# A change to a kernel

A Trainium2 kernel in raw Bass. Each change is traced through the code before it is run; then its result is given, and at the end why.

## The inputs

From the reference program:

~~~python
kernel_name = 'mk_vit_tower_d2_tok_img256_r4_c4d653'
~~~

The reference program's inputs, by name, type and shape:

~~~text
x: float32 [128, 1, 64, 64]
L0_tok_W: float32 [7, 64]
L0_tok_b: float32 [64]
L0_attn_Wk: float32 [64, 64]
L0_attn_bk: float32 [64]
L0_attn_Wq: float32 [64, 64]
L0_attn_bq: float32 [64]
L0_attn_Wv: float32 [64, 64]
L0_attn_bv: float32 [64]
L0_attn_Wr: float32 [64, 64]
L0_attn_br: float32 [64]
L0_ffn_gate_w: float32 [64, 16]
L0_ffn_gate_b: float32 [16]
L0_ffn_w1: float32 [16, 64, 128]
L0_ffn_w2: float32 [16, 64, 128]
L0_ffn_w3: float32 [16, 128, 64]
L1_attn_wqv_w: float32 [1536, 64]
L1_attn_wqv_b: float32 [1536]
L1_attn_wk: float32 [8, 64]
L1_attn_fanin_w: float32 [64, 64]
L1_attn_fanin_b: float32 [64]
L1_ffn_route_id: int32 [64]
L1_ffn_Wi: float32 [128, 64]
L1_ffn_bi: float32 [128]
L1_ffn_Wr: float32 [2, 16, 128, 128]
L1_ffn_br: float32 [2, 16, 128]
L1_ffn_Ws: float32 [2, 1, 128, 128]
L1_ffn_bs: float32 [2, 1, 128]
L1_ffn_Wo: float32 [64, 128]
L1_ffn_bo: float32 [64]
~~~

## The kernel

This version passes the check below. Parts that the changes do not touch are left out, as marked.

~~~python
from contextlib import ExitStack
import numpy as np
import concourse.bass as bass
from concourse import mybir
F32 = mybir.dt.float32
F16 = mybir.dt.float16
I32 = mybir.dt.int32
ALU = mybir.AluOpType
ACT = mybir.ActivationFunctionType
AX = mybir.AxisListType
P = 128
IMGS = 128
S = 64
D = 64
PAIRS = IMGS // 2
HEADS = 8
EXPERTS = 16
HID = 128
EPS = 1e-5
# ... lines 20 to 27 stand in the diff
KA = 96
QK = HEADS * D
def haar_rows(n):
    lo, hi = np.zeros((n // 2, n)), np.zeros((n // 2, n))
    for k in range(n // 2):
        lo[k, 2 * k] = lo[k, 2 * k + 1] = hi[k, 2 * k] = np.sqrt(0.5)
        hi[k, 2 * k + 1] = -np.sqrt(0.5)
    return lo, hi
def resize_rows(n, to=8):
    scale = n / to
    centre = (np.arange(to) + 0.5) * scale - 0.5
    w = np.maximum(0.0, 1.0 - np.abs(centre[:, None] - np.arange(n)[None, :]) / scale)
    return w / w.sum(1, keepdims=True)
def wavelet_operators():
    l1, h1 = haar_rows(64)
    l2, h2 = haar_rows(32)
    return np.stack([resize_rows(16) @ l2 @ l1, resize_rows(16) @ h2 @ l1, resize_rows(32) @ l1, resize_rows(32) @ h1])
MAPS = [(0, 0), (1, 0), (0, 1), (1, 1), (3, 2), (2, 3), (3, 3)]
def constants():
    ops = wavelet_operators()
    rows = np.zeros((2, 64, 4, 2, 8))
    for b in range(2):
        rows[b, :, :, b, :] = ops.transpose(2, 0, 1)
    cols = np.zeros((7, 2, 8, 2, 64))
    for m, (row, col) in enumerate(MAPS):
        cols[m, row % 2, :, row // 2] = ops[col]
    pick = np.zeros((4, 32, 8, 32, 4))
    for g in range(8):
        for x in range(4):
            for y in range(32):
                pick[0, 8 * x + g, g, y, x] = 1.0
                pick[1, 8 * x + g, g, y, x] = 1.0 / LO_SCALE
                pick[2, y, g, y, x] = -1.0
                pick[3, y, g, y, x] = -1.0 / LO_SCALE
    row_of = np.zeros((4, 32, 2, 4, 2))
    for m in range(4):
        for b in range(2):
            for a in range(2):
                row_of[m, 2 * b + a, b, m, a] = 1.0
    same_head = np.kron(np.eye(16), np.ones((8, 8)))
    rank = np.broadcast_to(EXPERTS - np.arange(EXPERTS), (P, EXPERTS))
    return {
        "c_rows": rows.reshape(P, 64).astype(np.float32),
        "c_cols": cols.reshape(7, 2 * 8 * P).astype(np.float32),
        "c_pick": pick.reshape(P, 8 * P).astype(np.float16),
        "c_row": row_of.reshape(P, 2 * HEADS).astype(np.float32),
        "c_head": same_head.astype(np.float32),
        "c_ident": np.eye(P, dtype=np.float32),
        "c_rank": np.ascontiguousarray(rank).astype(np.float32),
    }
def build(nc, a, out, scratch):
    with ExitStack() as ctx:
        def sb(name, shape, dt=F32):
# ... lines 81 to 102 left out
        absd0 = sb("absd0", [P, NA * 1024])
# ... lines 104 to 110 left out
        absd1 = sb("absd1", [P, NA * 1024])
# ... lines 112 to 139 left out
        xTq = sb("xTq", [KA, P])
        qk = sb("qk", [P, 2, 2, QK], F16)
        blocks = sb("blocks", [P, 2, 2, 2, QK], F16)
# ... lines 143 to 186 left out
        absd = [t[:, 0:NP * 1024].rearrange("p (n w) -> p n w", w=D) for t in (absd0, absd1)]
        abse = [t[:, NP * 1024:NA * 1024].rearrange("p (m n) -> p m n", m=4) for t in (absd0, absd1)]
# ... lines 189 to 201 left out
        X = {n: sem("d_" + n) for n in (
            "xs", "wk_in", "consts", "xT_ps", "xT_sb", "xTq", "q_ps", "k_ps", "qlo_ps", "klo_ps", "half", "tb0", "tb1",
            "diffD", "diffA", "red", "abs", "tree", "pooled", "e_ps", "esum", "et_ps", "etaken", "spread0", "spread1", "exp", "zr", "attk", "attq_ps", "attq",
# ... lines 205 to 292 left out
        def _(sp):
# ... lines 294 to 298 left out
            for b in range(2):
                at = slice(64 * b, 64 * b + 64)
                sp.dma_start(wk_bd[at, at], a["wk0_t"]).then_inc(attn_in, 16)
                sp.dma_start(wqv_bd[at, 0, at], a["wq0_t"]).then_inc(attn_in, 16)
                sp.dma_start(wqv_bd[at, 1, at], a["wv0_t"]).then_inc(attn_in, 16)
                sp.dma_start(wr_bd[at, at], a["wr0_t"]).then_inc(attn_in, 16)
                sp.dma_start(bk2[at, :], a["L0_attn_bk"].unsqueeze(1)).then_inc(attn_in, 16)
                sp.dma_start(br2[at, :], a["L0_attn_br"].unsqueeze(1)).then_inc(attn_in, 16)
                sp.dma_start(bqv[:, 0, b, :], a["L0_attn_bq"].partition_broadcast(P)).then_inc(attn_in, 16)
                sp.dma_start(bqv[:, 1, b, :], a["L0_attn_bv"].partition_broadcast(P)).then_inc(attn_in, 16)
            rows = scratch.rearrange("(u m c) d -> u m (c d)", u=8, m=P)
            for u in range(8):
                sp.wait_ge(tok_sb, u + 1)
                sp.dma_start(rows[u], tok_rows[:, u, :]).then_inc(tok_out, 16)
            sp.wait_ge(tok_out, 16 * 8)
            sp.dma_start(h[:], scratch.rearrange("(n m) d -> m n d", m=P)).then_inc(h_in, 16)
            sp.wait_ge(rowed_ps, 4)
            for n, w in enumerate(("L0_ffn_w1", "L0_ffn_w2")):
                for b in range(2):
                    sp.dma_start(w12_f[64 * b:64 * b + 64, n, :, :], a[w].rearrange("e d n -> d e n")).then_inc(w12_in, 16)
            sp.wait_ge(pads, PADS)
            sp.dma_start(w3[:], a["L0_ffn_w3"].rearrange("e n o -> n e o")).then_inc(moe_in, 16)
            sp.dma_start(gate[0:D, :], a["L0_ffn_gate_w"]).then_inc(moe_in, 16)
            sp.dma_start(gate[D:D + 1, :], a["L0_ffn_gate_b"].unsqueeze(0)).then_inc(moe_in, 16)
            sp.dma_start(rank[:], a["c_rank"]).then_inc(moe_in, 16)
            sp.dma_start(row_of[:], a["c_row"]).then_inc(l1_in, 16)
            sp.dma_start(pick[:].rearrange("p a b -> p (a b)"), a["c_pick"]).then_inc(moe_in, 16)
            sp.dma_start(wqv[0:D, :], a["wqv_t"]).then_inc(l1_in, 16)
            sp.dma_start(wqv[D:D + 1, :], a["L1_attn_wqv_b"].unsqueeze(0)).then_inc(l1_in, 16)
            sp.dma_start(fan[0:D, :], a["fanin_t"]).then_inc(l1_in, 16)
            sp.dma_start(fan[D:D + 1, :], a["L1_attn_fanin_b"].unsqueeze(0)).then_inc(l1_in, 16)
            sp.dma_start(route[:], a["L1_ffn_route_id"].unsqueeze(0)).then_inc(l1_in, 16)
            sp.dma_start(wi[0:D, :], a["wi_t"]).then_inc(mlp_in, 16)
            sp.dma_start(wi[D:D + 1, :], a["L1_ffn_bi"].unsqueeze(0)).then_inc(mlp_in, 16)
            sp.wait_ge(w12_ready, 2)
            sp.dma_start(wc, a["wrb_t"]).then_inc(mlp_in, 16)
            sp.dma_start(ws[:], a["wsb_t"]).then_inc(mlp_in, 16)
            sp.dma_start(wo[:], a["wo_t"]).then_inc(mlp_in, 16)
            sp.dma_start(bo[:], a["L1_ffn_bo"].partition_broadcast(P)).then_inc(mlp_in, 16)
            def spread_gates(g, b, first):
                sp.wait_ge(C["gT"], g + 1)
                for k in range(8):
                    if not (first and k < 4):
                        sp.wait_ge(C["yw"], 8 * g + k - 3)
                    sp.dma_start(gB[0:64, k % 4, :],
                                 gT[2 * k:P:EXPERTS, b, :].unsqueeze(1).to_broadcast([8, 8, 512])).then_inc(C[f"gb{k % 4}"], 16)
            for b in range(2):
                spread_gates(b, b, b == 0)
            with sp.Fori(1, G4 // 2) as i:
                for b in range(2):
                    spread_gates(2 * i + b, b, False)
            sp.wait_ge(C["sum"], G4)
            sp.wait_ge(xn_ready[2], 1)
            sp.dma_start(wk_b, a["L1_attn_wk"].partition_broadcast(D)).then_inc(X["wk_in"], 16)
            def fill_blocks(p, b, first):
                if not first:
                    sp.wait_ge(X["diffD"], ND * (2 * (p - 1) + b + 1))
                for kind in range(2):
                    for part in range(2):
                        if b == 0:
                            sp.wait_ge(X["half"], 4 * p + 2 * kind + part + 1)
                        for half in range(2):
                            src = qk[64 * b + 32 * half:64 * b + 32 * half + 32, kind, part, :]
                            to = slice(64 * kind + 32 * part, 64 * kind + 32 * part + 32)
                            dst = blocks[to, b, :, half, :] if kind == 0 else blocks[to, b, half, :, :]
                            sp.dma_start(dst, src.unsqueeze(1).to_broadcast([32, 2, QK])).then_inc(X[f"tb{b}"], 16)
            def spread(p, odd, b, j, first):
                if j == 0:
                    sp.wait_ge(X["red"], ND * (2 * p + b) + 8)
                else:
                    sp.wait_ge(X["red"], ND * (2 * p + b + 1))
                    sp.wait_ge(X["pooled"], 2 * p + b + 1)
                    sp.wait_ge(X["etaken"], p + 1)
                if not first:
                    sp.wait_ge(X["exp"], p)
                sp.dma_start(attn[64 * b + 32 * j:64 * b + 32 * j + 32, 0:S, :].rearrange("p s h -> p (s h)"),
                             score[:, odd, b, P * j:P * j + P]).then_inc(X[f"spread{b}"], 16)
            def load_pair(at):
                sp.dma_start(xs1[:, 0:D].unsqueeze(1), xn[:, at, :]).then_inc(X["xs"], 16)
            def pair(q, odd, at, following):
                fill_blocks(q, 1, at == 0)
                if at >= 1:
                    for j in range(2):
                        for b in range(2):
                            spread(q - 1, 1 - odd, b, j, at == 1)
                fill_blocks(q + 1, 0, False)
                load_pair(following)
            load_pair(slice(0, 1))
            fill_blocks(0, 0, True)
            load_pair(slice(1, 2))
            for q in range(4):
                pair(q, q % 2, q, slice(q + 2, q + 3))
            with sp.Fori(2, PAIRS // 2) as i:
                for odd in range(2):
                    pair(2 * i + odd, odd, 4, bass.ds(2 * i + odd + 2, 1))
            for j in range(2):
                for b in range(2):
                    spread(PAIRS - 1, 1, b, j, False)
            sp.wait_ge(X["tb0"], FILL * (PAIRS + 1))
            sp.wait_ge(X["xs"], 16 * (PAIRS + 2))
            for g in range(G4):
                sp.wait_ge(M["fin"], g + 1)
                sp.dma_start(out.rearrange("(p b) s d -> (b s) p d", b=2)[:, 4 * g:4 * g + 4, :],
                             h[:, 4 * g:4 * g + 4, :]).then_inc(M["out"], 16)
            sp.wait_ge(M["out"], 16 * G4)
        @block.tensor
        def _(pe):
            pe.wait_ge(tok_in, 16 * 4)
            for o in range(2):
                for c in range(8):
                    mm = pe.matmul(ps[6 + o][:, 64 * c:64 * c + 64], c_cols[:, o, c, :], tok_w[:], start=True, stop=True)
                mm.then_inc(mapw_ps, 1)
            def rows_of(u):
# ... lines 412 to 581 left out
                pe.transpose(ps[7][:, 0:P], xs1[:], ident[:]).then_inc(X["xT_ps"], 1)
            def queries(p, at):
                pe.wait_ge(X["xTq"], 2 * p + 2)
                if at >= 1:
                    pe.wait_ge(X["vf"], p - 1)
                pe.matmul(ps[6], xTq[:], wqv[:, 0:QK], start=True, stop=True).then_inc(X["q_ps"], 1)
            def keys(p, odd):
                pe.wait_ge(X["half"], 4 * p + 2)
                pe.matmul(ps[6], xT1[:, odd, :], wk_diag[:].rearrange("p h d -> p (h d)"), start=True, stop=True).then_inc(X["k_ps"], 1)
            def low(p, odd, kind):
                pe.wait_ge(X["half"], 4 * p + 2 * kind + 1)
                pe.matmul(ps[6], neg_eye[:], qk[:, kind, 0, :], start=False, stop=True, skip_group_check=True).then_inc(X["klo_ps" if kind else "qlo_ps"], 1)
            def values_b(p, odd, at):
                pe.wait_ge(X["half"], 4 * (p + 2))
                if at >= 3:
                    pe.wait_ge(X["attq"], p - 1)
                pe.matmul(ps[6], xT1[:, odd, :], wqv[:, 2 * QK:3 * QK], start=True, stop=True).then_inc(X["vb_ps"], 1)
            def values_f(p, odd):
                pe.wait_ge(X["vb"], p + 1)
                for image in range(2):
                    for half in range(2):
                        w = wqv[:, QK:2 * QK].rearrange("k (n o d) -> k n o d", o=2, d=D)[:, :, half, :]
                        mm = pe.matmul(ps[6][64 * half:64 * half + 64, 256 * image:256 * image + 256],
                                       xT1[:, odd, 64 * image:64 * image + 64], w, start=True, stop=True)
                mm.then_inc(X["vf_ps"], 1)
            def turn_attn(p):
                pe.wait_ge(X["attk"], p + 1)
                pe.wait_ge(X["half"], 4 * (p + 4))
                for n in range(4):
                    mm = pe.transpose(ps[6][:, P * n:P * n + P], attk[:, 2 * n:2 * n + 2, :].rearrange("p h s -> p (h s)"), ident[:])
                mm.then_inc(X["attq_ps"], 1)
            def attend(p, odd, part):
                if part == 0:
                    pe.wait_ge(X["etaken"], p + 2)
                    pe.wait_ge(X["attq"], p + 1)
                    pe.wait_ge(X["xTq"], 2 * p + 8)
                attend_part(p, odd, part)
            def attend_part(p, odd, part):
                if part == 0:
                    for n in range(4):
                        for image in range(2):
                            at = slice(64 * image, 64 * image + 64)
                            pe.matmul(ps[7][at, P:P + D], attq[:, n, at], vf[:, odd, image, n, :], start=(n == 0), stop=False)
                    return
                for n in range(4 * part - 4, 4 * part):
                    for image in range(2):
                        at = slice(64 * image, 64 * image + 64)
                        mm = pe.matmul(ps[7][at, P:P + D], attk[at, n, :], vb[at, odd, n, :], start=False, stop=(n == HEADS - 1))
                if part == 2:
                    mm.then_inc(X["o_ps"], 1)
            def turn_y(p):
                pe.wait_ge(X["y"], p + 1)
                pe.transpose(ps[7][:, 256:256 + P], osb[:, 1, :, :].rearrange("p a d -> p (a d)"), ident[:]).then_inc(X["yT_ps"], 1)
# ... lines 635 to 641 stand in the diff
                for m in range(4):
                    for b in range(2):
                        mm = pe.matmul(ps[7][32 * m:32 * m + 32, 0:2 * P], pair_ones[:, b, :], abse[b][:, m, :],
                                       start=(b == 0), stop=(b == 1))
                mm.then_inc(X["e_ps"], 1)
            def turn_e(p):
                pe.wait_ge(X["esum"], p + 1)
                for g in range(2):
                    mm = pe.matmul(ps[7][:, 256 + 16 * g:272 + 16 * g], esum[:, P * g:P * g + P], row_of[:], start=True, stop=True)
                mm.then_inc(X["et_ps"], 1)
            def image(q, b, at, extra):
# ... lines 653 to 659 stand in the diff
                        unit, bank, done = 2 * d, 2 * (d % 2), "diffD"
                        d += 1
                    else:
                        for n in range(2):
                            if not (at == 0 and b == 0 and u == 0):
                                pe.wait_ge(X["abs"], 2 * NA * s + 2 * u + n - 1)
                            if path == "A":
                                unit = 2 * (ND + u) + n
                                mm = pe.matmul(ps[4 + n], pick[:, unit % 8, :], blocks[:, b, unit // 16, unit // 8 % 2, :],
                                               start=True, stop=True)
                            else:
                                for m in range(2):
                                    mm = pe.matmul(ps[4 + n][:, 256 * m:256 * m + 256],
                                                   blocks[:, b, 1, 1, P * (2 * n + m):P * (2 * n + m) + P],
                                                   pick[:, 6:8, :].rearrange("p a b -> p (a b)"), start=True, stop=True)
                            mm.then_inc(X["diffA"], 1)
                        u += 1
                        extra(b, k)
                        continue
                    for n in range(2):
                        mm = pe.matmul(ps[bank + n], pick[:, unit % 8 + n, :], blocks[:, b, unit // 16, unit // 8 % 2, :],
                                       start=True, stop=True)
                    mm.then_inc(X[done], 1)
                    extra(b, k)
# ... lines 684 to 717 stand in the diff
            queries(0, 0)
            low(0, 0, 0)
            keys(0, 0)
            low(0, 0, 1)
            for q in range(4):
                pair(q, q % 2, q)
            with pe.Fori(2, PAIRS // 2) as i:
                for odd in range(2):
                    pair(2 * i + odd, odd, 4)
            last = PAIRS - 1
            values_b(last, 1, 4)
            turn_y(last - 2)
# ... lines 730 to 736 stand in the diff
                pe.wait_ge(X["attk"], p + 1)
                pe.wait_ge(X["vf"], PAIRS)
                for n in range(4):
                    mm = pe.transpose(ps[6][:, P * n:P * n + P], attk[:, 2 * n:2 * n + 2, :].rearrange("p h s -> p (h s)"), ident[:])
                mm.then_inc(X["attq_ps"], 1)
            def last_attend(p, odd):
                pe.wait_ge(X["sum"], p)
                pe.wait_ge(X["attq"], p + 1)
                for part in range(3):
                    attend_part(p, odd, part)
            def mlp_turn(g):
                pe.wait_ge(xn_ready[3], g // PARTS + 1)
                if g:
                    pe.wait_ge(M["xT"], g)
                for j in range(4):
                    m = 1 if j else 2
                    mm = pe.transpose(ps[0][0:D * m, P * j:P * j + P],
                                      xn[:, 4 * g + j:4 * g + j + m, :].rearrange("p n d -> p (n d)"), ident[:])
                mm.then_inc(M["xT_ps"], 1)
            def mlp_first(g):
                pe.wait_ge(M["xT"], g + 1)
                if g:
                    pe.wait_ge(M["h0"], g)
                pe.matmul(ps[1], wi[:], xT5[:, g % 2, :], start=True, stop=True).then_inc(M["h0_ps"], 1)
            def mlp_layer(g, l):
                pe.wait_ge(M[f"h{l}"], (1, 4)[l] * (g + 1))
                pe.wait_ge(M["selp"], g + 1)
                pe.wait_ge(M["seld"], g + 1)
                if g:
                    pe.wait_ge(M[f"h{l + 1}"], 4 * g)
                for j in range(4):
                    mm = pe.matmul(ps[2 + l][:, P * j:P * j + P], wsel[g % 3][:, l, j, 0:HID],
                                   hm[:, l, g % 2, P * j:P * j + P], start=True, stop=True)
                mm.then_inc(M[f"h{l + 1}_ps"], 1)
            def mlp_out(g):
                pe.wait_ge(M["h2"], 4 * (g + 1))
                if g:
                    pe.wait_ge(M["fin"], g)
                for j in range(4):
                    mm = pe.matmul(ps[4][:, D * j:D * j + D], hm[:, 2, g % 2, P * j:P * j + P], wo[:], start=True, stop=True)
                mm.then_inc(M["o_ps"], 1)
            last_turn(last - 1)
            last_attend(last - 1, 0)
            turn_y(last - 1)
            fan_in(last - 1)
            last_turn(last)
            pe.wait_ge(mlp_in, MLP_IN)
            for i in range(G4 + 4):
                if i < G4:
                    mlp_turn(i)
                if 1 <= i < G4 + 1:
                    mlp_first(i - 1)
                if 2 <= i < G4 + 2:
# ... lines 790 to 801 left out
        def _(act):
# ... lines 803 to 900 left out
            def prepare_x(p, odd):
                act.wait_ge(X["xT_ps"], p + 1)
                nc.scalar.copy(xT1[0:D, odd, :], ps[7][0:D, 0:P]).then_inc(X["xT_sb"], 1)
                for image in range(2):
                    at = slice(64 * image, 64 * image + 64)
                    nc.scalar.copy(xTq[0:D, at].rearrange("d (i x t) -> d x i t", i=2, x=4),
                                   ps[7][0:D, at].rearrange("d (x i t) -> d x i t", x=4, i=2)).then_inc(X["xTq"], 1)
            def high_q(p, first):
                act.wait_ge(X["q_ps"], p + 1)
                if not first:
                    act.wait_ge(X["tb0"], FILL * p)
                    act.wait_ge(X["tb1"], FILL * p)
                nc.scalar.activation(qk[:, 0, 0, :], ps[6], ACT.Copy, scale=1.0 / LO_SCALE).then_inc(X["half"], 1)
            def high_k(p):
                act.wait_ge(X["k_ps"], p + 1)
                nc.scalar.activation(qk[:, 1, 0, :], ps[6], ACT.Copy, scale=1.0 / LO_SCALE).then_inc(X["half"], 1)
            def low(p, kind):
                act.wait_ge(X["klo_ps" if kind else "qlo_ps"], p + 1)
                nc.scalar.copy(qk[:, kind, 1, :], ps[6]).then_inc(X["half"], 1)
            def values_b(p, odd, first):
                act.wait_ge(X["vb_ps"], p + 1)
                if not first:
                    act.wait_ge(X["o_ps"], p - 1)
                nc.scalar.copy(vb[:, odd].rearrange("p h d -> p (h d)"), ps[6]).then_inc(X["vb"], 1)
            def values_f(p, odd):
                act.wait_ge(X["vf_ps"], p + 1)
                nc.scalar.copy(vf[:, odd].rearrange("p i n d -> p (i n d)"), ps[6]).then_inc(X["vf"], 1)
            def absolute(s, odd, u, q, first):
                for n in range(2):
                    act.wait_ge(X["diffA"], 2 * NA * s + 2 * u + n + 1)
                    if u == 0 and n == 0 and not first:
                        act.wait_ge(X["pooled"], s - 1)
                    if u == NP and n == 0 and not first:
                        act.wait_ge(X["e_ps"], q)
                    if u < NP:
                        nc.scalar.activation(absd[odd][:, 16 * u + 8 * n:16 * u + 8 * n + 8, :],
                                             ps[4 + n].rearrange("p (h w) -> p h w", w=D), ACT.Abs).then_inc(X["abs"], 1)
                    else:
                        nc.scalar.activation(abse[odd][:, 2 * n:2 * n + 2, :].rearrange("p m n -> p (m n)"), ps[4 + n],
                                             ACT.Abs).then_inc(X["abs"], 1)
            def copy_e(p):
                act.wait_ge(X["e_ps"], p + 1)
                act.wait_ge(X["et_ps"], p)
                nc.scalar.copy(esum[:], ps[7][:, 0:2 * P]).then_inc(X["esum"], 1)
            def take_e(p, odd, at):
                act.wait_ge(X["et_ps"], p + 1)
                if at >= 2:
                    for b in range(2):
                        act.wait_ge(X[f"spread{b}"], SPREAD * (p - 1))
                nc.scalar.copy(score[:, odd, :, 240:256].rearrange("p b (g h) -> p g b h", g=2),
                               ps[7][:, 256:288].rearrange("p (g b h) -> p g b h", g=2, b=2)).then_inc(X["etaken"], 1)
            def exponentials(p, part, first):
                if part == 0:
                    act.wait_ge(X["spread0"], SPREAD * (p + 1))
                    act.wait_ge(X["spread1"], SPREAD * (p + 1))
                    if not first:
                        act.wait_ge(X["attk"], p)
                        act.wait_ge(X["zr"], p)
                for n in range(2 * part, 2 * part + 2):
                    op = nc.scalar.activation(expd[:, n, :], attn[:, :, n], ACT.Exp, scale=-(float(D) ** -0.5),
                                              accum_out=zst[:, 0, n:n + 1])
                if part == 3:
                    op.then_inc(X["exp"], 1)
            def turned_attn(p):
                act.wait_ge(X["attq_ps"], p + 1)
                nc.scalar.copy(attq[:].rearrange("p a b -> p (a b)"), ps[6]).then_inc(X["attq"], 1)
            def gate_o(p):
                act.wait_ge(X["o_ps"], p + 1)
                nc.scalar.activation(osb[:, 0, 0, :], ps[7][:, P:P + D], ACT.Tanh, scale=0.851).then_inc(X["tanh"], 1)
            def turned_y(p):
                act.wait_ge(X["yT_ps"], p + 1)
# ... lines 972 to 1017 stand in the diff
            low(0, 0)
            high_k(0)
            low(0, 1)
            for q in range(4):
                pair(q, q % 2, q)
            with act.Fori(2, PAIRS // 2) as i:
                for odd in range(2):
                    pair(2 * i + odd, odd, 4)
            last = PAIRS - 1
            values_b(last, 1, False)
            turned_y(last - 2)
            values_f(last, 1)
            copy_e(last)
            take_e(last, 1, 4)
            def root(c):
                act.wait_ge(ln_step[3], 11 * c + 6)
                at = slice(PAIRS // PARTS * c, PAIRS // PARTS * (c + 1))
                nc.scalar.activation(stat[:, 3, at], stat[:, 2, at], ACT.Sqrt).then_inc(ln_sd[3], 1)
            def mlp_turned(g):
                act.wait_ge(M["xT_ps"], g + 1)
                nc.scalar.copy(xT5[0:D, g % 2, :], ps[0][0:D, :]).then_inc(M["xT"], 1)
            def mlp_first(g):
                act.wait_ge(M["h0_ps"], g + 1)
                nc.scalar.activation(hm[:, 0, g % 2, :], ps[1], ACT.Relu).then_inc(M["h0"], 1)
            def mlp_layer(g, l):
                act.wait_ge(M[f"h{l + 1}_ps"], g + 1)
                if l and g >= 2:
                    act.wait_ge(M["o_ps"], g - 1)
                for j in range(4):
                    nc.scalar.activation(hm[:, l + 1, g % 2, P * j:P * j + P], ps[2 + l][:, P * j:P * j + P], ACT.Relu,
                                         bias=wsel[g % 3][:, l, j, HID:HID + 1]).then_inc(M[f"h{l + 1}"], 1)
            turned_attn(last - 1)
            gate_o(last - 1)
            turned_y(last - 1)
            for part in range(4):
                exponentials(last, part, False)
            root(0)
            turned_attn(last)
            for i in range(G4 + 3):
                if i % 4 == 2 and i // 4 + 1 < PARTS:
                    root(i // 4 + 1)
                if i < G4:
                    mlp_turned(i)
                if 1 <= i < G4 + 1:
                    mlp_first(i - 1)
                if 2 <= i < G4 + 2:
                    mlp_layer(i - 2, 0)
                if i >= 3:
                    mlp_layer(i - 3, 1)
                if i == 0:
                    gate_o(last)
                if i == 1:
                    turned_y(last)
        @block.vector
        def _(dve):
# ... lines 1073 to 1078 left out
            for t in (xT4[D:KA, :], xT1[D:KA], xTq[D:KA, :], yT[D:KA, :], gate[D:KA, :], wqv[D:KA, :], fan[D:KA, :], wi[D:KA, :], xT5[D:KA]):
                dve.memset(t, 0.0).then_inc(pads, 1)
            dve.wait_ge(pads, 14)
            for t in (xT4[D:D + 1, :], xT1[D:D + 1], xTq[D:D + 1, :], yT[D:D + 1, :], xT5[D:D + 1]):
# ... lines 1083 to 1242 left out
                    if not (at == 0 and k == 0):
                        weigh(g if k else g - 1, b if k else 1 - b, (k - 1) % 8, at if k else at - 1)
                    if k == 0:
                        low_x(g + 1, 1 - b)
                    if k == 2:
                        gates = gating(g + 1, 1 - b)
                        next(gates)
                    if k == 3 and at >= 1:
                        add_up(g - 1, last)
                    if k == 7:
                        for _ in gates:
                            pass
            low_x(0, 0)
            for _ in gating(0, 0):
                pass
            for b in range(2):
                moe_group(b, b, slice(4 * b - 4, 4 * b), b)
            with dve.Fori(1, G4 // 2) as i:
                for b in range(2):
                    moe_group(2 * i + b, b, bass.ds(8 * i + 4 * b - 4, 4), 2)
            weigh(G4 - 1, 1, 7, 2)
            add_up(G4 - 1, slice(4 * G4 - 4, 4 * G4))
            dve.wait_ge(C["sum"], G4)
            layernorm_dve(dve, 2)
            dve.memset(wk_diag[D:KA], 0.0)
            dve.tensor_scalar(neg_eye[:], ident[:], -LO_SCALE, None, ALU.mult).then_inc(X["consts"], 1)
            dve.wait_ge(l1_in, L1_IN)
            dve.tensor_scalar(wqv[:, 0:QK], wqv[:, 0:QK], LO_SCALE, None, ALU.mult).then_inc(X["consts"], 1)
            dve.wait_ge(X["wk_in"], 16)
            dve.scalar_tensor_tensor(out=wk_diag[0:D], in0=wk_b, scalar=LO_SCALE,
                                     in1=ident[0:D, 0:D].unsqueeze(1).to_broadcast([D, HEADS, D]),
                                     op0=ALU.mult, op1=ALU.mult).then_inc(X["consts"], 1)
            def reciprocals(p):
                dve.wait_ge(X["exp"], p + 1)
                dve.wait_ge(X["attk"], p)
                dve.reciprocal(zst[:, 1, :], zst[:, 0, :]).then_inc(X["zr"], 1)
            def gated(p):
                dve.wait_ge(X["tanh"], p + 1)
                dve.wait_ge(X["o_ps"], p + 1)
                dve.scalar_tensor_tensor(out=osb[:, 1, 0, :], in0=osb[:, 0, 0, :], scalar=1.0, in1=ps[7][:, P:P + D],
                                         op0=ALU.add, op1=ALU.mult).then_inc(X["y"], 1)
            def finish(p, slot):
                dve.wait_ge(X["fan_ps"], p + 1)
                dve.tensor_tensor(h[:, slot, :], ps[7][:, 192:256].unsqueeze(1), h[:, slot, :], ALU.add).then_inc(X["sum"], 1)
            def reduce(s, odd, b, d):
                dve.wait_ge(X["diffD"], ND * s + d + 1)
                bank = 2 * (d % 2)
                dve.tensor_reduce(score[:, odd, b, 16 * d:16 * d + 16],
                                  pp[:, bank:bank + 2, :].rearrange("p n (h w) -> p (n h) w", w=D), AX.X, ALU.add,
                                  apply_absolute_value=True).then_inc(X["red"], 1)
            def pair(q, odd, slot, at):
                for b in range(2):
                    if at >= 2:
# ... lines 1296 to 1305 stand in the diff
            for q in range(4):
                pair(q, q % 2, slice(q - 3, q - 2), q)
            with dve.Fori(2, PAIRS // 2) as i:
                for odd in range(2):
                    pair(2 * i + odd, odd, bass.ds(2 * i + odd - 3, 1), 4)
            last = PAIRS - 1
            reciprocals(last - 1)
            finish(last - 2, slice(last - 2, last - 1))
            dve.wait_ge(X["pooled"], 2 * last + 1)
            dve.wait_ge(X["abs"], 2 * NA * (2 * last + 1) + 2 * NP)
            dve.tensor_reduce(score[:, 1, 1, 16 * ND:16 * ND + 16 * NP], absd[1], AX.X, ALU.add).then_inc(X["pooled"], 1)
            def add_output(g):
                dve.wait_ge(M["o_ps"], g + 1)
                dve.wait_ge(M["hb"], g // PARTS + 1)
                hg = h[:, 4 * g:4 * g + 4, :]
                dve.tensor_tensor(hg, ps[4][:, 0:4 * D].rearrange("p (n d) -> p n d", d=D), hg, ALU.add).then_inc(M["fin"], 1)
            dve.wait_ge(wc_ready, 4)
            norm = layernorm_part(dve, 0)
            next(norm)
            gated(last - 1)
            next(norm)
            select_weights(dve, 0, (3,), "seld")
            reciprocals(last)
            next(norm)
            finish(last - 1, slice(last - 1, last))
            next(norm)
            select_weights(dve, 1, (3,), "seld")
            gated(last)
            for i in range(G4 + 4):
                if 3 <= i < G4 + 1:
                    select_weights(dve, i - 1, (3,), "seld")
                if i >= 4:
                    add_output(i - 4)
                if i < 4 * (PARTS - 1):
                    if i % 4 == 0:
                        norm = layernorm_part(dve, i // 4 + 1)
                    next(norm)
                if i == 1:
                    finish(last, slice(last, last + 1))
        @block.gpsimd
        def _(pool):
            def linear_q(g, step, stat, op, done):
                pool.wait_ge(B[step], g + 1)
                qq = qv[g % 2][:, :, 0, :].rearrange("p u (n k) -> p u n k", k=8)
                nc.gpsimd.tensor_tensor(qq, qq, qst[:, g % 2, stat].unsqueeze(3).to_broadcast([P, 4, 16, 8]), op).then_inc(B[done], 1)
            for g in range(G8):
                linear_q(g, "qmax", 0, ALU.subtract, "qcen")
                linear_q(g, "qrec", 2, ALU.mult, "qnorm")
            def load_x(g, at, first):
                if not first:
                    pool.wait_ge(C["xT_ps"], g)
                nc.gpsimd.tensor_copy(xs4[:].rearrange("p (n d) -> p n d", d=D), xn[:, at, :]).then_inc(C["xs"], 1)
            def moe_group(g, b, following):
# ... lines 1359 to 1383 left out
            def batch(s, p, odd, b, at):
                x = absd[b]
                pool.wait_ge(X["abs"], 2 * NA * s + 2 * NP)
                for m, w in enumerate((32, 16, 8, 4, 2)):
# ... lines 1388 to 1393 left out
                nc.gpsimd.tensor_tensor(score[:, odd, b, 16 * ND:16 * ND + 16 * NP].unsqueeze(2), x[:, :, 0:1], x[:, :, 1:2],
# ... lines 1395 to 1448 left out
~~~

## The check

Each version is built for the chip and then run in the instruction-level simulator with its race detector on. The run must end, and the outputs must be finite and agree with the reference within bounds. A version can fail by a data race, a semaphore race, a deadlock, NaN or inf, wrong values, a read of memory that it has not written, or a refusal by the build. The simulator fills memory that was never written with NaN and refuses most reads of bytes that still belong to an earlier tile.

## Change 1, to the kernel above

~~~diff
--- before.py
+++ after.py
@@ -20,8 +20,8 @@
 G4 = PAIRS // 4
 PARTS = 4
 G8 = PAIRS // 8
-ORDER = "DADDADDADDADADED"
-ND, NP = ORDER.count("D"), ORDER.count("A")
+ORDERS = ("DADADADDADDDADDE", "DDADADDADADDADDE")
+ND, NP = ORDERS[0].count("D"), ORDERS[0].count("A")
 NA = NP + 1
 W_SCALE = 64.0
 LO_SCALE = 2048.0
@@ -635,7 +635,9 @@
             def fan_in(p):
                 pe.wait_ge(X["yT"], p + 1)
                 pe.matmul(ps[7][:, 192:256], yT[:], fan[:], start=True, stop=True).then_inc(X["fan_ps"], 1)
-            def sum_e(p, first):
+            def sum_e(p, first, ahead=True):
+                if ahead:
+                    pe.wait_ge(X["xTq"], 2 * p + 6)
                 pe.wait_ge(X["abs"], 4 * NA * (p + 1))
                 if not first:
                     pe.wait_ge(X["etaken"], p)
@@ -653,7 +655,7 @@
                 s = 2 * q + b
                 d = u = 0
                 pe.wait_ge(X[f"tb{b}"], FILL * (q + 1))
-                for k, path in enumerate(ORDER):
+                for k, path in enumerate(ORDERS[b]):
                     if path == "D":
                         if not (at == 0 and b == 0 and d < 2):
                             pe.wait_ge(X["red"], ND * s + d - 1)
@@ -684,34 +686,37 @@
             def pair(q, odd, at):
                 def extra(b, k):
                     if b == 0:
-                        if k == 0 and at >= 1:
-                            values_b(q - 1, 1 - odd, at)
-                        if k == 1 and at >= 3:
+                        if k == 4 and at >= 3:
                             turn_y(q - 3)
-                        if k == 4 and at >= 3:
+                        if k == 6 and at >= 3:
                             fan_in(q - 3)
-                        if k == 5 and at >= 1:
+                        if k == 7 and at >= 1:
                             values_f(q - 1, 1 - odd)
                         if k == 8:
                             turn(q + 1, at)
-                        if k == 10:
+                        if k == 10 and at >= 1:
+                            sum_e(q - 1, at == 1)
+                        if k == 12:
                             queries(q + 1, at)
-                        if k == 11 and at >= 1:
-                            sum_e(q - 1, at == 1)
-                        if k == 13 and at >= 1:
-                            turn_e(q - 1)
-                        if k == 12:
+                        if k == 15:
                             low(q + 1, 1 - odd, 0)
-                        if k == 14:
-                            keys(q + 1, 1 - odd)
+                            if at >= 1:
+                                turn_e(q - 1)
                     else:
                         if k == 0:
+                            keys(q + 1, 1 - odd)
+                        if k == 3:
                             low(q + 1, 1 - odd, 1)
                         if at >= 2:
-                            if k == 5:
+                            if k == 7:
                                 turn_attn(q - 2)
-                            if 7 <= k < 10:
-                                attend(q - 2, odd, k - 7)
+                            if k == 10:
+                                attend(q - 2, odd, 0)
+                                attend(q - 2, odd, 1)
+                            if k == 11:
+                                attend(q - 2, odd, 2)
+                if at >= 1:
+                    values_b(q - 1, 1 - odd, at)
                 for b in range(2):
                     image(q, b, at, extra)
             turn(0, 0)
@@ -730,7 +735,7 @@
             values_f(last, 1)
             fan_in(last - 2)
             pe.wait_ge(X["sum"], last - 1)
-            sum_e(last, False)
+            sum_e(last, False, False)
             turn_e(last)
             pe.wait_ge(X["etaken"], PAIRS)
             def last_turn(p):
@@ -972,46 +977,43 @@
                 nc.scalar.activation(yT[0:D, :], ps[7][0:D, 256:256 + P], ACT.Copy, scale=0.5).then_inc(X["yT"], 1)
             def pair(q, odd, at):
                 s, first = 2 * q, at == 0
-                absolute(s, 0, 0, q, first)
                 if at >= 1:
                     values_b(q - 1, 1 - odd, at < 3)
+                absolute(s, 0, 0, q, first)
+                absolute(s, 0, 1, q, first)
                 if at >= 3:
                     turned_y(q - 3)
-                absolute(s, 0, 1, q, first)
+                absolute(s, 0, 2, q, first)
                 if at >= 1:
                     values_f(q - 1, 1 - odd)
-                absolute(s, 0, 2, q, first)
                 prepare_x(q + 1, 1 - odd)
                 absolute(s, 0, 3, q, first)
-                high_q(q + 1, False)
                 if at >= 1:
                     copy_e(q - 1)
                 absolute(s, 0, 4, q, first)
+                high_q(q + 1, False)
                 low(q + 1, 0)
+                absolute(s, 0, 5, q, first)
                 if at >= 1:
                     take_e(q - 1, 1 - odd, at - 1)
-                absolute(s, 0, 5, q, first)
+                high_k(q + 1)
                 s += 1
-                high_k(q + 1)
-                low(q + 1, 1)
                 absolute(s, 1, 0, q, first)
                 absolute(s, 1, 1, q, first)
+                low(q + 1, 1)
+                absolute(s, 1, 2, q, first)
                 if at >= 2:
                     turned_attn(q - 2)
-                absolute(s, 1, 2, q, first)
+                absolute(s, 1, 3, q, first)
                 if at >= 1:
-                    exponentials(q - 1, 0, at == 1)
-                absolute(s, 1, 3, q, first)
+                    for part in range(3):
+                        exponentials(q - 1, part, at == 1)
                 if at >= 2:
                     gate_o(q - 2)
-                if at >= 1:
-                    exponentials(q - 1, 1, at == 1)
                 absolute(s, 1, 4, q, first)
                 if at >= 1:
-                    exponentials(q - 1, 2, at == 1)
+                    exponentials(q - 1, 3, at == 1)
                 absolute(s, 1, 5, q, first)
-                if at >= 1:
-                    exponentials(q - 1, 3, at == 1)
             act.wait_ge(pads, PADS)
             prepare_x(0, 0)
             high_q(0, True)
@@ -1296,10 +1298,11 @@
                         dve.wait_ge(X[f"spread{b}"], SPREAD * (q - 1))
                     for d in range(ND):
                         reduce(2 * q + b, odd, b, d)
-                        if b == 0 and d == 0 and at >= 2:
-                            reciprocals(q - 2)
-                        if b == 0 and d == 3 and at >= 3:
-                            finish(q - 3, slot)
+                        if b == 0 and d == 3:
+                            if at >= 3:
+                                finish(q - 3, slot)
+                            if at >= 2:
+                                reciprocals(q - 2)
                         if b == 1 and d == 7 and at >= 2:
                             gated(q - 2)
             dve.wait_ge(X["hx"], 1)
~~~

### Trace

1. The diff, in order.
   - Constants: `ORDER` becomes `ORDERS`, one string per image, and `ND, NP` are counted from `ORDERS[0]` only. This touches score columns, `pick` units and the counts of `diffD`, `red` and `abs`.
   - `sum_e`: gains `ahead`, with a wait on `xTq` at 2p+6 before it writes `ps[7][:, 0:256]`.
   - `image`: enumerates `ORDERS[b]`.
   - Tensor `pair`: `extra` has new slots, and `values_b` moves ahead of the images. This touches `ps[6]`, `ps[7]`, `half`, `qlo_ps`, `klo_ps` and `vb_ps`.
   - Tail: `sum_e(last, False, False)`.
   - Scalar `pair`: reordered calls on the same semaphores.
   - Vector `pair`: `reciprocals` moves from d=0 to d=3, after `finish`.

2. The strings are counted letter by letter.
   - Old `"DADDADDADDADADED"`: D A D D A D D A D D A D A D E D. That is 16 letters: 10 D, 5 A, 1 E, so ND=10 and NP=5.
   - New `ORDERS[0]` `"DADADADDADDADDE"`: k=0 D, 1 A, 2 D, 3 A, 4 D, 5 A, 6 D, 7 D, 8 A, 9 D, 10 D, 11 A, 12 D, 13 D, 14 E. That is 15 letters: 9 D, 5 A, 1 E.
   - New `ORDERS[1]` `"DDADADDADADDADDE"`: D at 0, 1, 3, 5, 6, 8, 10, 11, 13, 14; A at 2, 4, 7, 9, 12; E at 15. That is 16 letters: 10 D, 5 A, 1 E.
   - So ND=9, NP=5 and NA=6, and the two images disagree on D.

3. What depends on ND? The units of the A path are `2 * (ND + u) + n`. With ND=9 the E path no longer lines up with column 240: the batched part of `score` becomes 144:224, while `take_e` still writes 240:256. Columns 224:240 then have no printed writer, although `spread` sends all of `score`. For b=1 the tensor engine would also emit ten D increments of `diffD` where `reduce` takes nine. These are faults of data and count that need later progress to show, so the first trip comes first.

4. Which slots of `extra` exist for image 0? `for k, path in enumerate(ORDERS[b])` gives k=0..14 when b=0, and each path ends with `extra(b, k)`. The slots 4, 6, 7, 8, 10 and 12 are reached. The slot `if k == 15: low(q + 1, 1 - odd, 0)` is not, and neither is the `turn_e(q - 1)` beneath it. Is there another call of `low(.., 0)` on the tensor engine? The prologue has `low(0, 0, 0)`, for pair 0 only. `if k == 3: low(q + 1, 1 - odd, 1)` under b=1 is kind 1 and increments `klo_ps`. So `qlo_ps` reaches 1 and no printed line takes it to 2.

5. First trip, q=0, at=0, image b=0, both engines by hand. The prologue runs `queries(0)`, `low(0,0,0)`, `keys(0)` and `low(0,0,1)`, against `high_q(0)`, `low(0,0)`, `high_k(0)` and `low(0,1)`: `half`=4, `q_ps`=1, `qlo_ps`=1, `klo_ps`=1.
   - A paths: u=0,1,2 at k=1,3,5. The waits are `abs` >= 2u+n-1, the first skipped. The scalar engine does `absolute` u=0, 1, 2, giving `abs`=6.
   - k=8: u=3 waits for `abs` 5 and 6, both met, and then `turn(1, 0)` runs. Its opening lines are left out. `prepare_x(1, 1)` takes `ps[7]` and brings `xTq` to 4.
   - `absolute` u=3 and u=4 follow, the latter fed by k=11. `abs`=10.
   - k=12: `queries(1, 0)` waits for `xTq` >= 4, met, so `q_ps`=2.
   - `high_q(1, False)` waits for `q_ps` >= 2 and for both `tb0` and `tb1` at FILL. The sync queue issues `fill_blocks(0, 0, True)` and, first in `pair(0, ..)`, `fill_blocks(0, 1, True)`; the latter has no wait for b=1. So `half`=5.
   - k=14: E, u=5, waits for `abs` 9 and 10, met.

6. Where does each queue stand next?
   - Scalar: `low(q + 1, 0)` with p=1 executes `act.wait_ge(X["qlo_ps"], 2)`. The value is 1.
   - Tensor: image b=1, after `tb1`. At k=0 the path is D with d=0 and s=1, waiting for `red` >= 9*1+0-1 = 8. The vector engine has reduced nine units of image 0, so this is met. Then `extra(1, 0)` calls `keys(1, 1)`, which opens with `pe.wait_ge(X["half"], 4 * p + 2)`, that is 6. The value is 5.
   - Who raises `half` to 6? The scalar engine's `low(1, 0)`, which is parked on `qlo_ps`. Who raises `qlo_ps`? Only the tensor `low` of kind 0, which has no call here. Neither wait can be met.
   - Sync: `fill_blocks(1, 0, False)` passes `half` >= 5 for part 0 once `diffD` allows, then needs 6 for part 1, and stops too.
   The three queues are therefore stuck for good.

7. Does anything reach a different failure before that? The moved `values_b` is under `at >= 1`, so it is not issued in q=0; the same holds for `sum_e`, `turn_e` and the attention slots. The vector change at d=3 needs at >= 2. Reads of `ps[4]` and `ps[5]` by `absolute` wait on `diffA`, and the next matmul into each waits on `abs`. D banks are `2 * (d % 2)`: for image 0, d=2 waits for `red` >= 1 before it rewrites banks 0 and 1, and `reduce` d=0 gives that increment. At the seam, the d=0 matmul of image 1 writes banks 0 and 1 after `red` >= 8, while `reduce` d=8, the ninth, may still be reading banks 0 and 1. Is that a bank conflict?

8. Resolving step 7: for image 0, d=8 uses bank 2*(8%2)=0, and d=7 uses banks 2 and 3. Image 1 with d=0 also uses bank 0, and its wait, `red` >= 8, covers only d=0..7. With ND=9, an odd number, the alternation breaks at the image boundary, and `reduce` d=8 of s=0 is not ordered before that matmul. The Trainium skill's PSUM page says that two engines touching one bank and quadrant at once is a collision that the hardware neither arbitrates nor stalls. By timing, k=13 holds d=8, the E path at k=14 has two more matmuls, and then comes the matmul of image 1. On the chip, the vector engine must finish d=8 within that interval for a clean run, unless image 1's other wait, `tb1`, delays longer; on trip 0 that was already met. So an unordered access is real, and it sits just before the hang.

9. Remaining places. `sum_e(.., ahead)` waits for `xTq` at 2(q-1)+6 = 2q+4, which `prepare_x(q + 1)` provides after `turn` at k=8, so k=10 closes. `reciprocals` after `finish` needs `fan_ps` from k=6, which is issued in time. Neither place affects trip 0.

10. Weighing: the missing k=15 slot makes the circular wait certain on every schedule, on the first trip: `half` stays at 5, 6 is needed, and `qlo_ps` stays at 1, 2 is needed. The unordered reuse of bank 0 at the image seam is the rival, because it could be reported just before the stop. The stale score columns come later still. A deadlock is the forecast, with a data race as the second possibility.

Verdict before the run: it deadlocks (chance of passing: 4 in 100).

### Result

The version failed with a data race.

~~~text
RaceCondition: Single-core race (core 0)
WRITE(blocks) without proper synchronization with prior op READ(blocks) which is PE instruction #1986, but this WRITE is only synchronized with PE instructions through #1985. The current op is SDMA packets on HWDGE queue of SP (qSPDynamicHW) engines 0,1,2,3,4,5,6,7,8,9,10,11,12,13,14,15 (#200 on engine 0).
Prior Instruction I-1976 :  PE Matmult wait:S[d_abs]>=9 out=[dt.float32@pp_set+2048:[[4096, 128], [1, 256]]] in=[dt.float16@pick_set+768:[[1024, 128], [1, 256]], dt.float16@blocks_set+1536:[[4096, 128], [1, 128]]] start_tensor_calc=True stop_tensor_calc=True tile_size=(128, 128) tile_position=(0, 0) 
Current Instruction I-254 :  SP DMACopy out=[dt.float16@blocks_set+512:[[4096, 32], [1024, 2], [1, 512]]] in=[dt.float16@qk_set+65536:[[2048, 32], [0, 2], [1, 512]]] queue=qSPDynamicHW mode=Copy oob_is_err=True cce_op=AluOpType.bypass single_packet=False ant_dge_precooked=False  update:S[d_tb0]+=16
~~~

## Trying a fix

The message says that an SP DMA for `tb0` rewrites `blocks` while PE #1986 is ordered only through #1985. PE #1986 waits for `d_abs` >= 9, that is 2*5+0-1 with s=0, u=5, n=0: the E path of image 0 in pair 0, reading `blocks_set+1536`. The DMA is `fill_blocks(1, 0, False)`, kind 0, half 1. It waits for `diffD` at ND, the last D matmul. The old order ended in `ED`, so that count stood behind the E reads; the new strings end in `E`, so it comes before them. A repair must wait for the last reader of either image. `diffA` gains 2 * NA per image, the last on the final E matmul, behind every D matmul in queue order. Changing this wait keeps both orders; no other printed refill of `blocks` needs it.

~~~diff
--- before.py
+++ after.py
@@ -353,5 +353,5 @@
             def fill_blocks(p, b, first):
                 if not first:
-                    sp.wait_ge(X["diffD"], ND * (2 * (p - 1) + b + 1))
+                    sp.wait_ge(X["diffA"], 2 * NA * (2 * (p - 1) + b + 1))
                 for kind in range(2):
                     for part in range(2):
~~~

The refill now follows the final E matmul of the image, whose own waits on `abs` need no refill, so no circle is added. The count holds for any number of D, since NA stays 6. The main risk is step 4: the slot at k=15 of image 0 is reached only by a string of sixteen letters, and a shorter one would now show as a deadlock or as the seam race of step 8. Left-out Pool waits are a smaller risk. Chance of passing: 66 in 100.

The patched version passed the check.

The pass bears out the cause: no race and no deadlock remained in the simulator; the patched version was not run on a chip. It cures the fault, since the refill now waits for the image's last reader. It gives up the overlap of that refill with the E matmuls, including the harmless overlap of the copies into parts of `blocks` that the E path does not read. The shorter string feared in the forecast is not there: `ORDERS[0]` has sixteen letters. An order ending in `D` would need another guard.

## Why change 1 failed

The rule comes from the code: `fill_blocks` may overwrite a part of `blocks` only after every matmul of the previous pair's image that reads that part has read it. Before the change the closing `D` protected these lines, because matmuls complete in program order. Nothing else orders the reported copy after the E matmuls, since `half` >= 5 follows only from `queries` at k=12: the Trainium skill's big-picture page says that engines run in parallel and synchronize only through semaphores. The E distances could mix two pairs; how often was not measured.

The trace in hindsight. Step 2 misquotes `ORDERS[0]`. Printed, it is `"DADADADDADDDADDE"`: D at 0, 2, 4, 6, 7, 9, 10, 11, 13, 14; A at 1, 3, 5, 8, 12; E at 15. That is 16 letters with ND=10, NP=5.

So the faults claimed in steps 3, 4 and 6 fall. In step 5 the counts of the prologue and the paths up to k=8 hold, but u=4 is at k=12 and E at k=15. The batched columns are 160:240, next to 240:256; the images agree; `if k == 15` is reached, so `qlo_ps` rises, and the circular wait of step 6, on which the forecast of step 10 rests, does not exist. The seam race of steps 7 and 8 falls too: image 1's d=0 waits `red` >= 10-1 = 9, which covers d=8 in bank 0. Step 8 also miscounts the E path, which has four matmuls, two for each `n`, and stands at k=15. The patched version left both strings as they were and passed.

Step 6 stood at the real place, writing that `fill_blocks(1, 0, False)` passes "once `diffD` allows", and took that count to cover all readers. Comparing the endings of the old and new strings with the E branch's reads of `blocks[:, b, 1, 1, ...]` would have shown the gap. Step 1 noted the strings without their changed ending.

To carry over. When a schedule string is reordered, check that the counts waited for before a buffer's reuse, taken together, are still reached only after the last reader of the bytes to be overwritten. Copy the string letter by letter before counting it.
